# A change to a kernel

A Trainium2 kernel in raw Bass. Each change is traced through the code before it is run; then its result is given, and at the end why.

## The inputs

From the reference program:

~~~python
kernel_name = 'mk_vit_tower_cls_d1_tok_img1024_r4_6bd7bc'
~~~

The reference program's inputs, by name, type and shape:

~~~text
x: float32 [8, 5, 128, 128]
cls_tok: float32 [1, 1, 256]
L0_tok_W: float32 [320, 256]
L0_tok_gamma: float32 [256]
L0_attn_w_qkv: float32 [768, 256]
L0_attn_w_out: float32 [256, 256]
L0_attn_b_out: float32 [256]
L0_ffn_gamma: float32 [256]
L0_ffn_beta: float32 [256]
L0_ffn_router_w: float32 [8, 256]
L0_ffn_W1: float32 [8, 256, 1024]
L0_ffn_W2: float32 [8, 1024, 256]
~~~

## The kernel

This version passes the check below. Parts that the changes do not touch are left out, as marked.

~~~python
from contextlib import ExitStack
import concourse.bass as bass
import numpy as np
from concourse import mybir
F32 = mybir.dt.float32
BF16 = mybir.dt.bfloat16
I32 = mybir.dt.int32
ALU = mybir.AluOpType
ACT = mybir.ActivationFunctionType
AX = mybir.AxisListType
P = 128
B, C, IMG = 8, 5, 128
PATCH = 8
GRID = IMG // PATCH
D = 256
NTOK = GRID * GRID + 1
ROWS = B * NTOK
HEADS, HD = 16, 16
E, F = 8, 1024
KC = D // P
# ... lines 21 to 23 left out
TT = NTOK + 1
OC = (TT + 31) // 32 * 32
KT = TT // 3
BANK = 512
TILES = GRID
# ... lines 29 to 42 left out
def shape_tables():
# ... lines 44 to 59 left out
    valid[B:, 16] = 0
# ... lines 61 to 68 left out
class Steps:
    def __init__(self, eng, sem, apart=None):
        self.eng, self.sem, self.n, self.turn, self.apart = eng, sem, 0, 0, apart
    def done(self, ins, apart=None):
        ins.then_inc(self.sem, 1)
        self.n += 1
        wait(self.eng, self.sem, self.turn + self.n, apart or self.apart)
# ... lines 76 to 80 left out
def wait(eng, sem, value, apart=None):
    if not isinstance(value, int) or value > 0:
        eng.wait_ge(sem, value)
        if apart is not None and not isinstance(value, int):
            eng.sem_inc(apart, 1)
def vit_block(nc, x, cls_tok, tok_w, tok_gamma, w_qkv, w_out, b_out, f_gamma, f_beta, router_w, w1, w2,
# ... lines 87 to 99 left out
        def add(self, name, shape, dt=F32):
            t = at(name, shape, dt, self.end)
            self.end += size(shape, dt)
            return t
    with ctx:
        keep = Region(base[0])
        h_tok = keep.add("h_tok", [P, 17, D])
# ... lines 107 to 111 left out
        gam_t = keep.add("gam_t", [P, D])
        bout = keep.add("bout", [P, D])
        gam_f = keep.add("gam_f", [P, D])
        bet_f = keep.add("bet_f", [P, D])
        r_t = keep.add("r_t", [P, KC, E])
        bst = [keep.add(f"bst{n}", [P, 4, 6]) for n in range(2)]
        mv = [keep.add(f"mv{n}", [P, 4, 2]) for n in range(2)]
        rs = [keep.add(f"rs{n}", [P, 4]) for n in range(2)]
        nb = [keep.add(f"nb{n}", [P, 4]) for n in range(2)]
        mhalf = keep.add("mhalf", [P, 2])
        wo_t = keep.add("wo_t", [P, 4, D])
        lwt = keep.add("lwt", [P, SLOTS])
        gid = keep.add("gid", [P, SLOTS], I32)
        sid = keep.add("sid", [P, SLOTS], I32)
        eid = keep.add("eid", [1, SLOTS], I32)
        lgt = keep.add("lgt", [P, 17, E])
        unused = keep.add("unused", [P, 1])
        g_idx = keep.add("g_idx", [P, 2, 1], I32)
        s_idx = keep.add("s_idx", [P, 2, 1], I32)
        ph = Region(keep.end)
        pt = ph.add("pt", [P, 8, 3 * TT])
        wqkv_t = ph.add("wqkv_t", [P, KC, 3 * D])
        cos = ph.add("cos", [P, TT])
        sin = ph.add("sin", [P, TT])
        st = Region(keep.end)
        oa = st.add("oa", [P, 2, 4, P])
        xnt = st.add("xnt", [P, 2, KC, P])
        xn = st.add("xn", [P, 4, D])
        ut = st.add("ut", [P, 4, D])
        assert st.end <= ph.end
        at_start = ph.end
        ao = Region(at_start)
        attn_t = ao.add("attn_t", [P, 4, B * TT])
        su = Region(at_start)
        wq_raw = su.add("wq_raw", [P, 6, D])
        wo_in = su.add("wo_in", [P, KC, D])
        wo_raw = su.add("wo_raw", [P, KC, 4, 4, 32])
        r_raw = su.add("r_raw", [E, D])
        tri_f = su.add("tri_f", [P, P])
        wt = su.add("wt", [FT, 3, D])
        xs = su.add("xs", [P, 2, NFEAT])
        xt = su.add("xt", [FT, 2, 3, P])
        zs = su.add("zs", [P, 2, D])
        assert su.end <= ao.end
        ro = Region(st.end)
# ... lines 157 to 181 left out
        assert ro2.end <= st.end
        fx = Region(keep.end)
        xg = fx.add("xg", [P, 2, D])
# ... lines 185 to 187 left out
        yb = fx.add("yb", [P, 2, D])
# ... lines 189 to 192 left out
        w2_sb = wr.add("w2_sb", [P, E, F // P, D])
# ... lines 194 to 199 left out
        zt = ov.add("zt", [P, KC, B * TT])
# ... lines 201 to 220 left out
        s_ps = ctx.enter_context(nc.psum_tensor("s_ps", [P, 2 * BANK], F32))
        st_ps = [ctx.enter_context(nc.psum_tensor(f"st_ps{i}", [P, 2 * BANK], F32)) for i in range(2)]
        o_ps = ctx.enter_context(nc.psum_tensor("o_ps", [P, BANK], F32))
        m_ps = ctx.enter_context(nc.psum_tensor("m_ps", [P, BANK], F32))
        bank = [s_ps[:, 0:BANK], s_ps[:, BANK:], st_ps[0][:, 0:BANK], st_ps[0][:, BANK:],
                st_ps[1][:, 0:BANK], st_ps[1][:, BANK:], o_ps[:, :], m_ps[:, :]]
        split_rows = nc.dram_tensor("split_rows", [3, 4, P, TT], BF16).ap()
        xn_rows = nc.dram_tensor("xn_rows", [ROWS, D], F32).ap()
        acc_rows = nc.dram_tensor("acc_rows", [ROWS + P, D], F32).ap()
        def sem(name):
            return ctx.enter_context(nc.semaphore(name))
        sp_passed, pool_passed, dve_passed = sem("sp_passed"), sem("pool_passed"), sem("dve_passed")
# ... lines 233 to 262 left out
        oa_ready, op_ready, h1_ready, u_ready, xa_ready, xg_done = (
            sem("oa_ready"), sem("op_ready"), sem("h1_ready"), sem("u_ready"), sem("xa_ready"), sem("xg_done"))
        bn3_done, bn4_done = sem("bn3_done"), sem("bn4_done")
        stats3, stats4, rstd3, rstd4 = sem("stats3"), sem("stats4"), sem("rstd3"), sem("rstd4")
        base_ready, xn_ready, xn_turned, xnt_ready, lg_ready, lg_read = (
            sem("base_ready"), sem("xn_ready"), sem("xn_turned"), sem("xnt_ready"), sem("lg_ready"), sem("lg_read"))
        xn_out, acc_out = [sem("xn_out0"), sem("xn_out1")], sem("acc_out")
# ... lines 270 to 283 left out
        at_b = attn_t[:, :, :].rearrange("p g (b t) -> p g b t", t=TT)
        at_grid = at_b[:, :, :, 1:NTOK].rearrange("p g b (h w) -> p g b h w", w=GRID)
# ... lines 286 to 311 left out
        PASSES = (B - 4) // 2
        def all_turns(eng, body, step=None, per=0):
# ... lines 314 to 322 left out
            body(B - 3, 1, "loop")
            body(B - 2, 0, "short")
            body(B - 1, 1, "last")
# ... lines 326 to 328 left out
        def all_steps(eng, body, step=None, per=0):
            for s in range(STEP0):
                body(s, s % 2)
            with eng.Fori(0, STEP_PASSES, 1) as i:
                if step is not None:
                    step.enter(i, 2 * per)
                body(2 * i + STEP0, STEP0 % 2)
                body(2 * i + (STEP0 + 1), (STEP0 + 1) % 2)
                if step is not None:
                    step.leave(STEP_PASSES)
            for s in range(STEP0 + 2 * STEP_PASSES, 12):
                body(s, s % 2)
        def some(w, count=TILES):
            return not isinstance(w, int) or 0 <= w < count
        def rows(w):
            return B if isinstance(w, int) and w == TILES else P
        def pair_end(pair):
            return min(2 * pair + 2, TILES + 1) if isinstance(pair, int) else 2 * pair + 2
# ... lines 347 to 359 left out
        def _(sp):
            for b in range(B):
# ... lines 362 to 371 left out
            def store_split(bb):
                wait(sp, rot_done, 4 * (bb + 1), apart=sp_passed)
                wait(sp, stack_in, 16 * LOADS * bb)
                sp.dma_start(split_rows.rearrange("r c p t -> p r c t"), parts[:, :, :, :]).then_inc(split_out, 16)
            def load_stack(bb, par, cold):
                wait(sp, split_out, 16 * (bb + 1), apart=sp_passed)
# ... lines 378 to 404 left out
            sp.wait_ge(norm_done, PRE + 4 * B)
            sp.wait_ge(proj_ready, 4 * B)
# ... lines 407 to 410 left out
            sp.wait_ge(oa_ready, TILES + 1)
# ... lines 412 to 414 left out
            acc_b = acc_rows[0:TILES * P].rearrange("(w b h) d -> b h w d", w=GRID, b=B)
            for b in range(B):
                sp.dma_start(out[b, 1:NTOK, :].rearrange("(h w) d -> h w d", w=GRID), acc_b[b]).then_inc(out_done, 16)
            sp.dma_start(out[:, 0, :], acc_rows[TILES * P:ROWS, :]).then_inc(out_done, 16)
            sp.wait_ge(out_done, 16 * (B + 1))
        @block.gpsimd
        def _(pool):
            step = Steps(pool, pool_step, apart=pool_passed)
# ... lines 423 to 427 left out
            def rstd(n, pair, q, ready, shift):
                p, m = (B, 1) if isinstance(pair, int) and pair == TILES // 2 else (P, 2)
                sl = slice(2 * q, 2 * q + m)
                step.done(pool.tensor_scalar(rs[n][0:p, sl], mv[n][0:p, sl, 1], EPS, None, ALU.add))
                last = pool.tensor_tensor(out=rs[n][0:p, sl], in0=rs[n][0:p, sl], in1=mhalf[0:p, 0:m], op=ALU.pow)
                if shift:
                    step.done(last)
                    step.done(pool.tensor_scalar(nb[n][0:p, sl], mv[n][0:p, sl, 0], -1.0, None, ALU.mult))
                    last = pool.tensor_tensor(out=nb[n][0:p, sl], in0=nb[n][0:p, sl], in1=rs[n][0:p, sl], op=ALU.mult)
                last.then_inc(ready, 1)
                wait(pool, ready, pair + 1, apart=pool_passed)
            def tokens_step(s, q):
                if some(s - 2, 9):
                    wait(pool, stats2, s - 1, apart=pool_passed)
                    if isinstance(s, int):
                        wait(pool, z_ready, 2 * (s - 2) - 2)
                    rstd(1, s - 2, q, rstd2, True)
                for k in range(2):
                    w = 2 * s + k - 2
                    if some(w):
                        wait(pool, normed, w + 1, apart=pool_passed)
                        pool.tensor_tensor(out=h_tok[:, w, :], in0=h_tok[:, w, :], in1=gam_t[:, :],
                                           op=ALU.mult).then_inc(gamma_done, 1)
                        wait(pool, gamma_done, w + 1, apart=pool_passed)
                if some(s, 8):
                    wait(pool, stats1, s + 1, apart=pool_passed)
                    rstd(0, s, q, rstd1, False)
            all_steps(pool, tokens_step, step, 4)
            def turn_rot(bb, c):
                wait(pool, rot_in, 4 * bb + c + 1)
                s = c
                step.done(pool.tensor_tensor(out=rot2[:, s, :], in0=rot2[:, s, :], in1=sin[:, :], op=ALU.mult))
                pool.tensor_tensor(out=rot1[:, s, :], in0=rot1[:, s, :], in1=rot2[:, s, :],
                                   op=ALU.add).then_inc(x_ready, 1)
            def rest1(bb, c):
# ... lines 463 to 465 left out
                pool.tensor_tensor(out=rot2[:, s, :], in0=rot1[:, s, :], in1=parts[:, 0, c, :],
                                   op=ALU.subtract).then_inc(r_ready, 1)
            def rest2(bb, c):
                wait(pool, p2_ready, 4 * bb + c + 1)
                s = c
                pool.tensor_tensor(out=parts[:, 2, c, :], in0=rot2[:, s, :], in1=parts[:, 1, c, :],
                                   op=ALU.subtract).then_inc(rot_done, 1)
            def max_parts(bb, g):
                s = g % 2
                wait(pool, s_read, HEADS * bb + 4 * g + 4, apart=pool_passed)
                wait(pool, mt_ready, 4 * bb + g - 1, apart=pool_passed)
                step.done(pool.tensor_scalar(mneg[:, s, :, :], mx[:, s, :, :], -1.0, None, ALU.mult))
                step.done(pool.tensor_copy(mpt[:, s, :, 0, :], mneg[:, s, :, :]))
                step.done(pool.tensor_tensor(out=mres[:, :, :], in0=mneg[:, s, :, :], in1=mpt[:, s, :, 0, :], op=ALU.subtract))
                step.done(pool.tensor_copy(mpt[:, s, :, 1, :], mres[:, :, :]))
                pool.tensor_tensor(out=mpt[:, s, :, 2, :], in0=mres[:, :, :], in1=mpt[:, s, :, 1, :],
                                   op=ALU.subtract).then_inc(mp_ready, 1)
# ... lines 483 to 490 left out
                        rest1(b + 2, c)
                        if c < 3:
                            rest2(b + 2, c)
                if kind != "last":
                    max_parts(b + 1, 1)
                if mids:
                    rest2(b + 2, 3)
            pool.wait_ge(small_in, 16 * SMALL_DMAS)
            pool.tensor_scalar(vv[0:KT, :, 2, :, HD:32], vv[0:KT, :, 2, :, HD:32], tab[0:KT, T_VM:T_VM + 1], None,
                               ALU.mult).then_inc(init_done, 1)
            for bb in range(2):
                for c in range(4):
                    rest1(bb, c)
                    rest2(bb, c)
            all_turns(pool, turn, step, PER_TURN)
            def norms_step(s, q):
                if some(s, 9):
                    wait(pool, stats3, s + 1, apart=pool_passed)
# ... lines 509 to 516 stand in the diff
                        p = rows(w)
                        wait(pool, u_ready, w + 1, apart=pool_passed)
# ... lines 519 to 525 stand in the diff
                for n in (1, 2):
                    pool.tensor_tensor(out=vals[:, half, 3 + n, :], in0=vals[:, half, 2, :],
                                       in1=wpart[:, n, half].unsqueeze(2).to_broadcast([P, 17, SLOTS]),
                                       op=ALU.mult).then_inc(wv_ready, 1)
            pool.wait_ge(gid_ready, 1)
            pool.wait_ge(xn_out[0], 16 * 10)
            pool.wait_ge(xn_out[1], 16 * 9)
            pool.wait_ge(acc_out, 16 * 3)
            def gather(t, par):
                wait(pool, x_turned, t - 1)
                wait(pool, xg_in[par], 8 * (t - par), apart=pool_passed)
                step.done(pool.tensor_copy(g_idx[:, par, :], gid[:, bass.ds(t, 1)]))
                pool.indirect_dma_start(xg[:, par, :], None, xn_rows[:, :],
                                        bass.IndirectOffsetOnAxis(g_idx[:, par, :], 0)).then_inc(xg_in[par], 16)
            def scatter(t, par):
                wait(pool, y_added, 16 * t, apart=pool_passed)
                step.done(pool.tensor_copy(s_idx[:, par, :], sid[:, bass.ds(t, 1)]))
                wait(pool, y_ready, t + 1, apart=pool_passed)
# ... lines 544 to 560 left out
        def _(act):
            act.dma_start(eye[:, :], eye_in).then_inc(tok_in, 16)
            act.dma_start(gam_t[:, :], tok_gamma.unsqueeze(0).to_broadcast([P, D])).then_inc(tok_in, 16)
            act.dma_start(h_tok[0:B, 16, :], cls_tok[0].to_broadcast([B, D])).then_inc(tok_in, 16)
# ... lines 565 to 572 left out
            for dst, src in ((bout, b_out), (gam_f, f_gamma), (bet_f, f_beta)):
                act.dma_start(dst[:, :], src.unsqueeze(0).to_broadcast([P, D])).then_inc(small_in, 16)
            def copy_x(w, par):
                wait(act, tok_turned, w - 1)
                act.activation(xs[:, par, :].rearrange("p (r q) -> p r q", q=PATCH), xin[:, :, w, :],
                               ACT.Copy).then_inc(xs_ready, 1)
            def copy_h(w, par):
                wait(act, tok_proj, w + 1)
                act.activation(h_tok[:, w, :], bank[2 + par][:, 0:D], ACT.Copy).then_inc(h_raw, 1)
            def copy_zt(w, par):
                wait(act, z_turned, w + 1)
                if rows(w) == B:
                    src = bank[4 + par][:, 0:KC * B].rearrange("p (k b) -> p k b", k=KC)
                    act.activation(zt_b[:, :, :, 0], src, ACT.Copy).then_inc(zt_written, 1)
                    return
                src = bank[4 + par][:, 0:D].rearrange("p (k b h) -> p k b h", k=KC, b=B)
                for k in range(KC):
                    last = act.activation(zt_grid[:, k, :, :, w], src[:, k, :, :], ACT.Copy)
                last.then_inc(zt_written, 1)
            def make_z(w, k, q):
                p, slot = rows(w), 2 * q + k
                act.activation(zs[0:p, k, :], h_tok[0:p, w, :], ACT.Identity, bias=nb[1][0:p, slot:slot + 1],
                               scale=rs[1][0:p, slot:slot + 1]).then_inc(z_ready, 1)
            def tokens_step(s, q):
                if some(s - 3, 9):
                    wait(act, rstd2, s - 2)
                for k in range(2):
                    if some(2 * s + k - 6, TILES + 1):
                        make_z(2 * s + k - 6, k, 1 - q)
                for k in range(2):
                    w = 2 * s + k
                    if some(w + 2):
                        copy_x(w + 2, k)
                    if some(w):
                        copy_h(w, k)
                for k in range(2):
                    if some(2 * s + k - 6, TILES + 1):
# ... lines 610 to 612 left out
            all_steps(act, tokens_step)
            def part1(bb, c):
# ... lines 615 to 617 left out
                act.activation(parts[:, 0, c, :], rot1[:, c, :], ACT.Copy).then_inc(p1_ready, 1)
            def part2(bb, c):
                wait(act, r_ready, 4 * bb + c + 1)
                act.activation(parts[:, 1, c, :], rot2[:, c, :], ACT.Copy).then_inc(p2_ready, 1)
            def copy_z(bb):
                wait(act, v_ready, 3 * bb)
                act.activation(zb[:, :, :], zt_b[:, :, bb, :], ACT.Copy).then_inc(zb_ready, 1)
            def copy_v(bb, par, t):
# ... lines 626 to 628 left out
                src = m_ps[0:KT, 0:D].rearrange("p (h i) -> p h i", i=HD)
                scale = tab[0:KT, T_VM:T_VM + 1] if t == 2 else 1.0
                act.activation(dst, src, ACT.Copy, scale=scale).then_inc(v_written, 1)
            def copy_mt(bb, g):
                wait(act, mt_ready, 4 * bb + g + 1)
                act.activation(mtb[:, g % 2, :], m_ps[0:12, :].bitcast(BF16)[:, 0:TT], ACT.Copy).then_inc(mt_copied, 1)
            def copy_ob(bb, g):
                wait(act, ob_ready, 4 * bb + g + 1)
                act.activation(at_b[:, g, bb, :], ob[:, 0:TT], ACT.Copy).then_inc(norm_done, 1)
# ... lines 638 to 661 left out
                        if j == 13:
                            copy_mt(b + 1, 0)
                    if kind in ("first", "loop") and j == 15:
                        copy_z(b + 2)
            act.wait_ge(init_done, INIT)
            act.wait_ge(zt_done, 1)
            act.wait_ge(pt_cleared, 1)
            act.sem_inc(exp_done, PRE)
            copy_z(0)
            for bb in range(2):
                for c in range(4):
                    part1(bb, c)
                    part2(bb, c)
                if bb == 0:
                    for t in range(3):
                        copy_v(0, 0, t)
            all_turns(act, turn)
            copy_ob(B - 1, 2)
            copy_ob(B - 1, 3)
            def copy_oa(w, par):
                wait(act, op_ready, w - 1)
                if rows(w) == B:
                    act.activation(oa[:, par, :, 0:B], at_b[:, :, :, 0], ACT.Copy).then_inc(oa_ready, 1)
                else:
                    for g in range(4):
                        last = act.activation(oa[:, par, g, :].rearrange("p (b h) -> p b h", b=B),
                                              at_grid[:, g, :, :, w], ACT.Copy)
                    last.then_inc(oa_ready, 1)
            def norm(dst, src, n, slot, p):
                return act.activation(dst, src, ACT.Identity, bias=nb[n][0:p, slot:slot + 1],
                                      scale=rs[n][0:p, slot:slot + 1])
            def norms_step(s, q):
                for k in range(2):
                    if some(2 * s + k + 1, TILES + 1):
                        copy_oa(2 * s + k + 1, 1 - k)
                for k in range(2):
                    w = 2 * s + k - 2
                    if some(w, TILES + 1):
# ... lines 700 to 712 stand in the diff
                        p, slot = rows(w), 2 * (1 - q) + k
                        wait(act, xn_turned, w + 1)
                        act.dma_start(xn_rows[bass.ds(w * P, p), :], xn[0:p, slot, :]).then_inc(xn_out[k], 16)
                        act.activation(xnt[:, k, :, 0:p], bank[2 + k][:, 0:KC * p].rearrange("p (k q) -> p k q", k=KC),
                                       ACT.Copy).then_inc(xnt_ready, 1)
            act.wait_ge(norm_done, PRE + 4 * B)
            for k in range(2):
                act.sem_inc(xn_out[k], 16)
            copy_oa(0, 0)
            all_steps(act, norms_step)
            act.wait_ge(base_ready, TILES + 1)
            act.dma_start(acc_rows[0:TILES * P].rearrange("(w p) d -> p w d", p=P), h_tok[:, 0:TILES, :]).then_inc(acc_out, 16)
            act.dma_start(acc_rows[TILES * P:ROWS, :], h_tok[0:B, TILES, :]).then_inc(acc_out, 16)
            act.dma_start(acc_rows[ROWS:ROWS + P, :], h_tok[:, 0, :]).then_inc(acc_out, 16)
            act.wait_ge(ro_d, 1)
            act.activation(prob[:, :, :], tmp8[:, :, :], ACT.Exp, scale=1.0 / TEMP).then_inc(ex_ready, 1)
            act.activation(unused[:, :], tab[:, 0:1], ACT.Silu)
            def copy_xgt(t, par):
                wait(act, x_turned, t + 1)
                act.activation(xgt[:, par, :, :], bank[4][:, 0:D].rearrange("p (k q) -> p k q", k=KC),
                               ACT.Copy).then_inc(xgt_ready, 1)
            def silu(t, par):
                wait(act, g2_ready, t - 1)
                for half in range(2):
                    wait(act, g1_ready, 2 * t + half + 1)
                    act.activation(ht[:, par, half * 4:half * 4 + 4, :],
                                   bank[2 * par + half].rearrange("p (c q) -> p c q", c=4), ACT.Silu).then_inc(silu_done, 1)
            act.wait_ge(list_ready, 1)
# ... lines 741 to 746 left out
        def _(dve):
# ... lines 748 to 750 left out
            def setup_qkv():
                dve.wait_ge(raw_in, 16 * RAW_DMAS)
                for n in range(3):
                    dve.wait_ge(setup_ready, n + 1)
                    dve.tensor_copy(wqkv_t[:, :, 2 * n * P:(2 * n + 2) * P].rearrange("p k (o q) -> p o k q", o=2),
                                    bank[6 + n % 2].rearrange("p (o k q) -> p o k q", o=2, k=KC)).then_inc(setup_read, 1)
            def setup_out():
# ... lines 758 to 761 left out
                for n in range(2):
                    dve.wait_ge(setup_ready, n + 4)
                    dve.tensor_copy(wo_t[:, 2 * n:2 * n + 2, :].rearrange("p g d -> p (g d)"),
                                    bank[n]).then_inc(setup_read, 1)
                dve.wait_ge(setup_ready, 6)
                dve.tensor_copy(r_t[:, :, :], bank[0][:, 0:KC * E].rearrange("p (k e) -> p k e", k=KC)).then_inc(setup_read, 1)
            dve.wait_ge(tok_in, 16 * TOK_DMAS)
            dve.tensor_copy(eyeb[:, :], eye[:, :]).then_inc(raw_ready, 1)
            def copy_xt(w, par):
                wait(dve, tok_turned, w + 1)
                wait(dve, tok_proj, w - 1)
                dve.tensor_copy(xt[:, par, :, :], bank[par][0:FT, 0:3 * P].rearrange("p (c q) -> p c q", c=3)).then_inc(xt_ready, 1)
            def moments(n, pair, q, bn_done, ready):
                wait(dve, bn_done, pair_end(pair), apart=dve_passed)
                for k in range(2):
                    if some(2 * pair + k, TILES + 1):
                        p = rows(2 * pair + k)
                        last = dve.bn_aggr(mv[n][0:p, 2 * q + k, :], bst[n][0:p, 2 * q + k, :])
                last.then_inc(ready, 1)
            def tokens_step(s, q):
                if some(2 * s + 1):
                    copy_xt(2 * s + 1, 1)
                for k in range(2):
                    w = 2 * s + k - 4
                    if some(w, TILES + 1):
                        p = rows(w)
                        wait(dve, gamma_done, w + 1 if p == P else TILES, apart=dve_passed)
                        if p == B:
                            wait(dve, rstd2, s - 3)
                        dve.bn_stats(bst[1][0:p, 2 * q + k, :], h_tok[0:p, w, :]).then_inc(bn2_done, 1)
                if some(s - 2, 9):
                    moments(1, s - 2, q, bn2_done, stats2)
                for k in range(2):
                    w, slot = 2 * s + k - 2, 2 * (1 - q) + k
                    if some(w):
                        wait(dve, rstd1, s)
                        dve.tensor_scalar(h_tok[:, w, :], h_tok[:, w, :], mv[0][:, slot, 0:1], rs[0][:, slot:slot + 1],
                                          ALU.subtract, ALU.mult).then_inc(normed, 1)
                for k in range(2):
                    w = 2 * s + k
                    if some(w):
                        wait(dve, h_raw, w + 1, apart=dve_passed)
                        dve.bn_stats(bst[0][:, 2 * q + k, :], h_tok[:, w, :]).then_inc(bn1_done, 1)
                        if k == 0 and some(w + 2):
                            copy_xt(w + 2, 0)
                if some(s, 8):
                    moments(0, s, q, bn1_done, stats1)
# ... lines 809 to 811 left out
            all_steps(dve, tokens_step)
            dve.wait_ge(xs_ready, TILES)
            dve.memset(qs[SPLIT:P, :, :, :], 0.0).then_inc(qs_cleared, 1)
            dve.wait_ge(zt_written, TILES + 1)
# ... lines 816 to 818 left out
            def rotate(bb, c):
                wait(dve, proj_ready, 4 * bb + c + 1)
                wait(dve, rot_done, 4 * (bb - 1) + c + 1, apart=dve_passed)
                dve.stream_shuffle(rot2[:, c, :], m_ps[:, 0:TT], ROTATE)
                dve.tensor_tensor(out=rot1[:, c, :], in0=m_ps[:, 0:TT], in1=cos[:, :], op=ALU.mult).then_inc(rot_in, 1)
# ... lines 824 to 831 left out
            def normal(bb, g, stage):
# ... lines 833 to 838 left out
                elif stage == 2:
                    step.done(dve.tensor_tensor(out=oq_b[:, :, 0:HD], in0=ot_b[:, :, 0:HD],
                                                in1=rec[:, :].unsqueeze(2).to_broadcast([P, OC // 32, HD]),
                                                op=ALU.mult))
# ... lines 843 to 863 left out
            dve.memset(o_ps[:, D:OC], 1.0).then_inc(o_cleared, 1)
# ... lines 865 to 867 left out
            for bb in range(2):
                for i in range(6):
                    n = 4 * bb + i
                    if i < 4:
                        src = bank[FIRST_BANKS[bb][i]][:, 0:TT]
# ... lines 873 to 875 left out
                        dve.tensor_tensor(out=rot1[:, i, :], in0=src, in1=cos[:, :], op=ALU.mult).then_inc(rot_in, 1)
                    if 1 <= i < 5:
                        dve.wait_ge(turned0, n)
                        dve.tensor_tensor(out=rot2[:, i - 1, :], in0=rot2[:, i - 1, :], in1=sin[:, :],
                                          op=ALU.mult).then_inc(sined0, 1)
                    if i >= 2:
                        dve.wait_ge(sined0, n - 1)
                        dve.wait_ge(rot_in, n - 1)
                        dve.tensor_tensor(out=rot1[:, i - 2, :], in0=rot1[:, i - 2, :], in1=rot2[:, i - 2, :],
                                          op=ALU.add).then_inc(x_ready, 1)
            dve.tensor_tensor(out=h_tok[:, 0:TILES, :], in0=h_tok[:, 0:TILES, :],
                              in1=bout[:, :].unsqueeze(1).to_broadcast([P, TILES, D]),
                              op=ALU.add).then_inc(bias_added, 1)
            dve.tensor_tensor(out=h_tok[0:B, 16, :], in0=h_tok[0:B, 16, :], in1=bout[0:B, :],
                              op=ALU.add).then_inc(bias_added, 1)
            setup_out()
            all_turns(dve, turn, step, 8)
            for g in (2, 3):
                for stage in range(4):
# ... lines 895 to 900 stand in the diff
                        wait(dve, op_ready, w + 1)
                        dve.tensor_tensor(out=h_tok[0:p, w, :], in0=bank[k][0:p, 0:D], in1=h_tok[0:p, w, :],
                                          op=ALU.add).then_inc(h1_ready, 1)
# ... lines 904 to 934 stand in the diff
                        p = rows(w)
                        wait(dve, lg_ready, w + 1)
                        dve.tensor_copy(lgt[0:p, w, :], bank[4 + k][0:p, 0:E]).then_inc(lg_read, 1)
            dve.sem_inc(lg_read, PRE)
            dve.wait_ge(bias_added, 2)
            all_steps(dve, norms_step)
            def b17(ap):
                return ap.unsqueeze(2).to_broadcast([P, 17, E])
            desc = tab[:, T_DESC:T_DESC + E].unsqueeze(1).to_broadcast([P, 17, E])
            dve.wait_ge(lg_read, PRE + TILES + 1)
            step.done(dve.tensor_reduce(out=col[0][:, :], in_=lgt[:, :, :], op=ALU.max, axis=AX.X))
            dve.tensor_tensor(out=tmp8[:, :, :], in0=lgt[:, :, :], in1=b17(col[0][:, :]), op=ALU.subtract).then_inc(ro_d, 1)
            dve.wait_ge(ex_ready, 1)
            step.done(dve.tensor_reduce(out=col[0][:, :], in_=prob[:, :, :], op=ALU.add, axis=AX.X))
            step.done(dve.reciprocal(col[1][:, :], col[0][:, :]))
            step.done(dve.tensor_tensor(out=prob[:, :, :], in0=prob[:, :, :], in1=b17(col[1][:, :]), op=ALU.mult))
            for k in range(2):
                step.done(dve.tensor_reduce(out=topw[:, k, :], in_=prob[:, :, :], op=ALU.max, axis=AX.X))
                step.done(dve.tensor_tensor(out=tmp8[:, :, :], in0=prob[:, :, :], in1=b17(topw[:, k, :]), op=ALU.is_equal))
                step.done(dve.tensor_tensor(out=tmp8[:, :, :], in0=tmp8[:, :, :], in1=desc, op=ALU.mult))
                step.done(dve.tensor_reduce(out=col[0][:, :], in_=tmp8[:, :, :], op=ALU.max, axis=AX.X))
                step.done(dve.tensor_tensor(out=sel[k][:, :, :], in0=desc, in1=b17(col[0][:, :]), op=ALU.is_equal))
                if k == 0:
                    step.done(dve.scalar_tensor_tensor(out=prob[:, :, :], in0=sel[0][:, :, :], scalar=-4.0,
                                                       in1=prob[:, :, :], op0=ALU.mult, op1=ALU.add))
            step.done(dve.tensor_tensor(out=tmp8[:, :, :], in0=sel[0][:, :, :], in1=sel[1][:, :, :], op=ALU.add))
            dve.tensor_tensor(out=mask[:, :, :], in0=tmp8[:, :, :], in1=b17(tab[:, T_VALID:T_VALID + 17]),
                              op=ALU.mult).then_inc(mask_ready, 1)
            tw = topw[:, :, :].rearrange("p k t -> p (k t)")
            step.done(dve.tensor_copy(wpart[:, 0, :], tw))
            step.done(dve.tensor_tensor(out=wres[:, :], in0=tw, in1=wpart[:, 0, :], op=ALU.subtract))
            step.done(dve.tensor_copy(wpart[:, 1, :], wres[:, :]))
            step.done(dve.tensor_tensor(out=wpart[:, 2, :], in0=wres[:, :], in1=wpart[:, 1, :], op=ALU.subtract))
            dve.wait_ge(rank_ready, 2)
            step.done(dve.tensor_copy(tot[:, :, :], bank[1][:, 0:17 * E].rearrange("p (t e) -> p e t", e=E)))
            step.done(dve.tensor_tensor_scan(cum[:, :, :].rearrange("p e t -> p (e t)"), tab[:, T_RESET:T_END],
                                             tot[:, :, :].rearrange("p e t -> p (e t)"), 0.0, ALU.mult, ALU.add))
            step.done(dve.tensor_tensor(out=tot[:, :, :], in0=cum[:, :, :], in1=tot[:, :, :], op=ALU.subtract))
# ... lines 973 to 975 left out
            step.done(dve.tensor_tensor_scan(ntl[:, 1, :], tab[:, T_VALID:T_VALID + E], ntl[:, 0, :], 0.0, ALU.mult, ALU.add))
            step.done(dve.tensor_tensor(out=ntl[:, 2, :], in0=ntl[:, 1, :], in1=ntl[:, 0, :], op=ALU.subtract))
            step.done(dve.tensor_scalar(ntl[:, 2, :], ntl[:, 2, :], float(P), None, ALU.mult))
            step.done(dve.tensor_tensor(out=posn[:, :, :], in0=bank[0][:, 0:17 * E].rearrange("p (t e) -> p t e", e=E),
# ... lines 980 to 982 left out
            for k in range(2):
                step.done(dve.tensor_tensor(out=tmp8[:, :, :], in0=posn[:, :, :], in1=sel[k][:, :, :], op=ALU.mult))
# ... lines 985 to 993 left out
            dve.wait_ge(xn_out[0], 16 * 10)
            dve.wait_ge(xn_out[1], 16 * 9)
            for k in range(2):
# ... lines 997 to 1001 left out
                for n, src in ((0, tab[:, T_IDHI:T_IDHI + 17]), (1, tab[:, T_IDLO:T_IDLO + 17]), (3, wpart[:, 0, half])):
                    dve.tensor_tensor(out=vals[:, half, n, :], in0=vals[:, half, 2, :], in1=b17n(src, SLOTS), op=ALU.mult)
# ... lines 1004 to 1011 left out
            step.done(dve.tensor_copy(lst[:, :, :], bank[2][:, 0:6 * SLOTS].rearrange("p (v s) -> p v s", v=6)))
            step.done(dve.scalar_tensor_tensor(out=lst[:, 0, :], in0=lst[:, 0, :], scalar=float(P), in1=lst[:, 1, :],
                                               op0=ALU.mult, op1=ALU.add))
# ... lines 1015 to 1017 left out
            step.done(dve.tensor_scalar(lst[:, 2, :], lst[:, 2, :], -1.0, 1.0, ALU.mult, ALU.add))
            step.done(dve.scalar_tensor_tensor(out=lst[:, 0, :], in0=lst[:, 2, :], scalar=tab[:, T_DUMMY:T_DUMMY + 1],
                                               in1=lst[:, 0, :], op0=ALU.mult, op1=ALU.add))
# ... lines 1021 to 1026 left out
            def scale_y(t, par):
                wait(dve, g2_ready, t + 1)
                wait(dve, y_added, 16 * (t - 1))
                dve.tensor_scalar(yb[:, par, :], bank[5 + par][:, 0:D], lwt[:, bass.ds(t, 1)], None, ALU.mult).then_inc(y_ready, 1)
# ... lines 1031 to 1039 left out
        def _(pe):
            def mm(out_, lhs, rhs, start, stop):
                return pe.matmul(out_, lhs, rhs, start=start, stop=stop)
            def setup_qkv():
                pe.wait_ge(raw_in, 16 * RAW_DMAS)
                for n in range(3):
                    wait(pe, setup_read, n - 1)
                    for a in range(2):
                        for k in range(KC):
                            c0 = (2 * a + k) * P
                            last = pe.transpose(bank[6 + n % 2][:, c0:c0 + P], wq_raw[:, 2 * n + a, k * P:(k + 1) * P], eye[:, :])
                    last.then_inc(setup_ready, 1)
            def setup_out():
                pe.wait_ge(raw_ready, 3)
                for n in range(2):
                    for a in range(2):
                        for o in range(KC):
                            c0 = (2 * a + o) * P
                            last = pe.transpose(bank[n][:, c0:c0 + P],
# ... lines 1059 to 1061 left out
                for k in range(KC):
                    last = pe.transpose(bank[0][:, k * E:(k + 1) * E], r_raw[:, k * P:(k + 1) * P], eye[0:E, 0:E])
                last.then_inc(setup_ready, 1)
                pe.wait_ge(setup_read, 6)
            def turn_x(w, par):
                wait(pe, xs_ready, w + 1)
                wait(pe, xt_ready, w - 1)
                for c in range(3):
                    last = pe.transpose(bank[par][0:FT, c * P:(c + 1) * P], xs[:, par, CUT[c]:CUT[c] + FT], eye[:, :])
                last.then_inc(tok_turned, 1)
            def project(w, par):
                wait(pe, xt_ready, w + 1)
                wait(pe, h_raw, w - 1)
                for c in range(3):
                    last = mm(bank[2 + par][:, 0:D], xt[:, par, c, :], wt[:, c, :], c == 0, c == 2)
                last.then_inc(tok_proj, 1)
            def turn_z(w, par, p=P):
                wait(pe, z_ready, w + 1)
                for k in range(KC):
                    last = pe.transpose(bank[4 + par][:, k * p:(k + 1) * p], zs[0:p, par, k * P:(k + 1) * P], eye[0:p, 0:p])
                last.then_inc(z_turned, 1)
            def tokens_step(s, q):
                for k in range(2):
                    w = 2 * s + k
                    if some(w + 1):
                        turn_x(w + 1, 1 - k)
                    if some(w):
                        project(w, k)
                    if some(w - 6, TILES + 1):
                        turn_z(w - 6, k, rows(w - 6))
# ... lines 1092 to 1095 left out
            all_steps(pe, tokens_step)
            def wide(ps, lhs, rhs):
                for t in range(3):
                    l = lhs(t)
                    if t == 1:
                        a = BANK - TT
                        mm(ps[0:KT, TT:BANK], l, rhs[:, 0:a], True, True)
                        mm(ps[0:KT, BANK:2 * TT], l, rhs[:, a:TT], True, True)
                    else:
                        last = mm(ps[0:KT, t * TT:(t + 1) * TT], l, rhs, True, True)
# ... lines 1106 to 1117 left out
            def weigh(bb, par, g, t):
# ... lines 1119 to 1123 left out
                for j in range(4):
                    h = 4 * g + j
                    last = mm(o_ps[32 * j:32 * j + 32, 0:TT], vv[:, par, t, h, :],
# ... lines 1127 to 1129 left out
            def misc(use, prev):
# ... lines 1131 to 1133 left out
                if what == "p":
                    for k in range(KC):
                        last = mm(m_ps[:, 0:TT], wqkv_t[:, k, n_ * P:(n_ + 1) * P], zt_b[:, k, bb, :], k == 0, k == KC - 1)
                    last.then_inc(proj_ready, 1)
                elif what == "v":
                    wait(pe, zb_ready, bb + 1)
                    for k in range(KC):
                        last = mm(m_ps[0:KT, 0:D], zb[:, k, n_ * KT:(n_ + 1) * KT], wqkv_t[:, k, 2 * D:3 * D], k == 0, k == KC - 1)
# ... lines 1142 to 1168 left out
            pe.wait_ge(o_cleared, 1)
            for bb in range(2):
                for c in range(4):
                    for k in range(KC):
                        last = mm(bank[FIRST_BANKS[bb][c]][:, 0:TT], wqkv_t[:, k, c * P:(c + 1) * P], zt_b[:, k, bb, :],
                                  k == 0, k == KC - 1)
                    last.then_inc(proj_ready, 1)
            prev = (0, "p", 1, 3)
            for t in range(3):
                use = (0, "v", 0, t)
                misc(use, prev)
                prev = use
            setup_out()
            pe.wait_ge(init_done, INIT)
            pe.wait_ge(qs_cleared, 1)
            pe.sem_inc(pv_done, PRE)
            all_turns(pe, turn)
            for t in range(3):
                weigh(B - 1, 1, 3, t)
            def out_project(w, par, p=P):
                wait(pe, oa_ready, w + 1)
                wait(pe, h1_ready, w - 1)
                for g2 in range(4):
                    last = mm(bank[par][0:p, 0:D], oa[:, par, g2, 0:p], wo_t[:, g2, :], g2 == 0, g2 == 3)
                last.then_inc(op_ready, 1)
            def turn_xn(w, par, slot, p):
                wait(pe, xn_ready, w + 1)
                for k in range(KC):
                    last = pe.transpose(bank[2 + par][:, k * p:(k + 1) * p], xn[0:p, slot, k * P:(k + 1) * P], eye[0:p, 0:p])
                last.then_inc(xn_turned, 1)
            def logits(w, par, p=P):
                wait(pe, xnt_ready, w + 1)
                wait(pe, lg_read, PRE + w - 1)
                for k in range(KC):
                    last = mm(bank[4 + par][0:p, 0:E], xnt[:, par, k, 0:p], r_t[:, k, :], k == 0, k == KC - 1)
                last.then_inc(lg_ready, 1)
            def norms_step(s, q):
                for k in range(2):
                    w = 2 * s + k
                    if some(w - 6, TILES + 1):
                        turn_xn(w - 6, k, 2 * (1 - q) + k, rows(w - 6))
                    if some(w, TILES + 1):
                        out_project(w, k, rows(w))
                for k in range(2):
                    if some(2 * s + k - 6, TILES + 1):
                        logits(2 * s + k - 6, k, rows(2 * s + k - 6))
            pe.wait_ge(norm_done, PRE + 4 * B)
            all_steps(pe, norms_step)
            pe.wait_ge(mask_ready, 1)
            flat = mask[:, :, :].rearrange("p t e -> p (t e)")
            mm(bank[0][:, 0:17 * E], trib[:, :], flat, True, True).then_inc(rank_ready, 1)
            mm(bank[1][:, 0:17 * E], onesb[:, :], flat, True, True).then_inc(rank_ready, 1)
            for c in range(34):
                if c % 17 == 0:
                    pe.wait_ge(oh_ready, c // 17 + 1)
                    pe.wait_ge(wv_ready, 2 * (c // 17 + 1))
                last = mm(bank[2][:, 0:6 * SLOTS], ohp[:, c, :], vals[:, c, :, :].rearrange("p v s -> p (v s)"), c == 0, c == 33)
            last.then_inc(list_ready, 1)
            def turn_g(t, par):
                wait(pe, xg_in[par], 8 * (t - par) + 16)
                wait(pe, xgt_ready, t)
                for k in range(KC):
                    last = pe.transpose(bank[4][:, k * P:(k + 1) * P], xg[:, par, k * P:(k + 1) * P], eye[:, :])
                last.then_inc(x_turned, 1)
            def gemm1(t, par):
                wait(pe, xgt_ready, t + 1)
                wait(pe, w1_ready, KC * (t + 1))
                for half in range(2):
                    wait(pe, silu_done, 2 * t - 3 + half)
                    for c in range(4):
                        for k in range(KC):
                            f0 = (half * 4 + c) * P
                            last = mm(bank[2 * par + half][:, c * P:(c + 1) * P], w1c[:, par, k, f0:f0 + P],
                                      xgt[:, par, k, :], k == 0, k == KC - 1)
                    last.then_inc(g1_ready, 1)
            def gemm2(t, par, e):
                wait(pe, y_ready, t - 1)
                for c in range(F // P):
                    if c % 4 == 0:
                        wait(pe, silu_done, 2 * t + c // 4 + 1)
                    last = mm(bank[5 + par][:, 0:D], ht[:, par, c, :], w2_sb[:, e, c, :], c == 0, c == F // P - 1)
# ... lines 1250 to 1267 left out
def kernel(x, cls_tok, L0_tok_W, L0_tok_gamma, L0_attn_w_qkv, L0_attn_w_out, L0_attn_b_out, L0_ffn_gamma,
# ... lines 1269 to 1278 left out
    args["out"] = nc.dram_tensor("out", (B, NTOK, D), F32, kind="ExternalOutput").ap()
# ... lines 1280 to 1282 left out
~~~

## The check

Each version is built for the chip and then run in the instruction-level simulator with its race detector on. The run must end, and the outputs must be finite and agree with the reference within bounds. A version can fail by a data race, a semaphore race, a deadlock, NaN or inf, wrong values, a read of memory that it has not written, or a refusal by the build. The simulator fills memory that was never written with NaN and refuses most reads of bytes that still belong to an earlier tile.

## Change 1, to the kernel above

~~~diff
--- before.py
+++ after.py
@@ -509,8 +509,7 @@
                     rstd(0, s, q, rstd3, True)
                 if some(s - 1, 9):
                     wait(pool, stats4, s, apart=pool_passed)
-                    wait(pool, xa_ready, 2 * (s - 1) - 2, apart=pool_passed)
-                    rstd(1, s - 1, 1 - q, rstd4, True)
+                    rstd(1, s - 1, 1 - q, rstd4, False)
                 for k in range(2):
                     w = 2 * s + k - 2
                     if some(w, TILES + 1):
@@ -519,7 +518,7 @@
                         pool.tensor_tensor(out=h_tok[0:p, w, :], in0=h_tok[0:p, w, :], in1=ut[0:p, 2 * (1 - q) + k, :],
                                            op=ALU.add).then_inc(base_ready, 1)
                         wait(pool, base_ready, w + 1, apart=pool_passed)
-            all_steps(pool, norms_step, step, 6)
+            all_steps(pool, norms_step, step, 4)
             for k in range(2):
                 half = slice(17 * k, 17 * k + 17)
                 pool.wait_ge(wp_ready, k + 1)
@@ -700,13 +699,6 @@
                         p, slot = rows(w), 2 * (1 - q) + k
                         wait(act, rstd3, s)
                         norm(ut[0:p, slot, :], h_tok[0:p, w, :], 0, slot, p).then_inc(u_ready, 1)
-                for k in range(2):
-                    w = 2 * s + k - 4
-                    if some(w, TILES + 1):
-                        p, slot = rows(w), 2 * q + k
-                        wait(act, rstd4, s - 1)
-                        wait(act, xn_out[k], 8 * (w - k))
-                        norm(xn[0:p, slot, :], ut[0:p, slot, :], 1, slot, p).then_inc(xa_ready, 1)
                 for k in range(2):
                     w = 2 * s + k - 6
                     if some(w, TILES + 1):
@@ -895,6 +887,14 @@
                     normal(B - 1, g, stage)
             def norms_step(s, q):
                 for k in range(2):
+                    w, slot = 2 * s + k - 2, 2 * (1 - q) + k
+                    if some(w, TILES + 1):
+                        p = rows(w)
+                        wait(dve, u_ready, w + 1, apart=dve_passed)
+                        dve.bn_stats(bst[1][0:p, slot, :], ut[0:p, slot, :]).then_inc(bn4_done, 1)
+                if some(s - 1, 9):
+                    moments(1, s - 1, 1 - q, bn4_done, stats4)
+                for k in range(2):
                     w = 2 * s + k
                     if some(w, TILES + 1):
                         p = rows(w)
@@ -904,31 +904,24 @@
                     w, slot = 2 * s + k - 4, 2 * q + k
                     if some(w, TILES + 1):
                         p = rows(w)
-                        wait(dve, xa_ready, w + 1)
-                        dve.tensor_tensor(out=xn[0:p, slot, :], in0=xn[0:p, slot, :], in1=gam_f[0:p, :],
-                                          op=ALU.mult).then_inc(xg_done, 1)
+                        wait(dve, xn_out[k], 8 * (w - k))
+                        dve.wait_ge(stats4, s - 1)
+                        dve.scalar_tensor_tensor(out=xn[0:p, slot, :], in0=ut[0:p, slot, :], scalar=mv[1][0:p, slot, 0:1],
+                                                 in1=gam_f[0:p, :], op0=ALU.subtract, op1=ALU.mult).then_inc(xg_done, 1)
                     w = 2 * s + k
                     if some(w, TILES + 1):
                         p = rows(w)
                         wait(dve, h1_ready, w + 1, apart=dve_passed)
                         dve.bn_stats(bst[0][0:p, 2 * q + k, :], h_tok[0:p, w, :]).then_inc(bn3_done, 1)
-                if some(s, 9):
-                    moments(0, s, q, bn3_done, stats3)
-                for k in range(2):
-                    w, slot = 2 * s + k - 2, 2 * (1 - q) + k
-                    if some(w, TILES + 1):
-                        p = rows(w)
-                        wait(dve, u_ready, w + 1, apart=dve_passed)
-                        dve.bn_stats(bst[1][0:p, slot, :], ut[0:p, slot, :]).then_inc(bn4_done, 1)
-                if some(s - 1, 9):
-                    moments(1, s - 1, 1 - q, bn4_done, stats4)
-                for k in range(2):
                     w, slot = 2 * s + k - 4, 2 * q + k
                     if some(w, TILES + 1):
                         p = rows(w)
                         wait(dve, xg_done, w + 1)
-                        dve.tensor_tensor(out=xn[0:p, slot, :], in0=xn[0:p, slot, :], in1=bet_f[0:p, :],
-                                          op=ALU.add).then_inc(xn_ready, 1)
+                        wait(dve, rstd4, s - 1)
+                        dve.scalar_tensor_tensor(out=xn[0:p, slot, :], in0=xn[0:p, slot, :], scalar=rs[1][0:p, slot:slot + 1],
+                                                 in1=bet_f[0:p, :], op0=ALU.mult, op1=ALU.add).then_inc(xn_ready, 1)
+                if some(s, 9):
+                    moments(0, s, q, bn3_done, stats3)
                 for k in range(2):
                     w = 2 * s + k - 6
                     if some(w, TILES + 1):
~~~

### Trace

1. The diff, hunk by hunk.
- Pool `norms_step`: drops the `xa_ready` wait; `rstd(1, ..., rstd4, False)` no longer writes `nb[1]`.
- Pool `all_steps`: `per` goes from 6 to 4.
- ACT: the `xn` norm block goes, with its waits on `rstd4` and `xn_out[k]` and its increment of `xa_ready`.
- DVE, head: `bn_stats` into `bst[1]` and `moments(1, ...)` move to the front of the step.
- DVE, middle: `xn = (ut - mean) * gam_f`, after waits on `xn_out[k]` and `stats4`; then `xn = xn * rs[1] + bet_f`, after `xg_done` and `rstd4`. `moments(0, ...)` moves behind them.

2. Step count on Pool. `rstd` with shift calls `step.done` three times, without shift once. 3 + 1 = 4, which matches `per=4`. Closed.

3. Arithmetic and operands. The first op gives (ut - mean)*gamma, the second multiplies by rstd and adds beta, which is the same layer norm. The scalars are [p,1] fp32 slices in SBUF, and every operand starts at partition 0. `rs[1]` is written by Pool for pair s-2 at step s-1 and `rstd4 >= s-1` covers it. `mv[1]` for pair s-2 gives `stats4` = s-1, which is waited for. Both are legal and written in time.

4. Is `ut` overwritten too early? ACT at step s writes pair s-1 over pair s-3. DVE now reads pair s-3 at step s-1. ACT waits for `rstd3 >= s`, which needs `stats3 >= s`, from `moments(0, s-1)` at the end of DVE step s-1. Before that, DVE waited for `xg_done` on both tiles of pair s-3. Last case: tile 16 goes to slot 0 at ACT step 9; tile 12 was read at DVE step 8, ahead of `stats3` = 9. Closed by `wait(dve, xg_done, w + 1)` placed before `moments(0, ...)`.

5. Is `mv[1]` or `bst[1]` reused too early? `moments(1, s-1)` at DVE step s writes the slot of pair s-3. Pool's read of it came before `rstd4` = s-2, waited for at DVE step s-1; DVE's own read is covered by `xg_done` at step s-1. `bst[1]` of pair s-3 was read before `stats4` = s-2, also waited for at step s-1. Both are ordered.

6. Is `rs[1]` reused too early, now that the `xa_ready` wait is gone? Pool step s writes pair s-1 over pair s-3, which the second DVE op read at step s-1. For s = 4: PE ran `turn_xn` on tiles 2 and 3 (pair 1) after `xn_ready` 3 and 4, before the projections of tiles 8 and 9. DVE waits for `op_ready` 10 before `stats3` = 5, and Pool waits for that.
At s = 9 Pool's step itself has only the wait `stats4 >= 9` ahead of the write: tile 16 overwrites slot 0, read for tile 12 at DVE step 8. That read precedes the signalling `bn_aggr` in DVE's queue. The Trainium skill's DVE page says the next op does not start until the pipe is empty (one that is not held starts earlier), and its PSUM page calls that queue strict FIFO. The warning there concerns read-after-write on the same engine, while this is a finished read ahead of another engine's write. The stream_shuffle before the `rot_in` increment leans on the same order. No fault follows.

7. Can it deadlock? At step s DVE's head needs `u_ready` of pair s-1, from ACT after `rstd3 >= s`, from DVE step s-1. ACT's `copy_oa(2s+2)` needs `op_ready` 2s+1, from PE's projection of tile 2s, which needs `xn_ready` of tile 2s-6 (DVE step s-1) and `h1_ready` 2s-1 (DVE step s-1). DVE's `rstd4 >= s-1` comes from Pool step s-1. The awaited `xn_out` count comes from ACT step s-1. No cycle appears.

8. The moved wait on `xn_out[k]`. ACT preloads 16. Write i as the pair index of a tile, i = (w-k)/2. The DMA of pair i raises the count by 16, up to 16(i+2). DVE at step s writes pair i = s-2 and waits for 8(w-k) = 16(s-2), which is the preload plus pairs 0 to s-4.
- s = 2: value 0, skipped where it is a Python integer.
- s = 3: value 16, met by the preload, which ACT issues before any of these DMAs.
- s = 4: value 32, meant to be the preload plus DMA 0.
- s = 9, k = 0: value 112, meant to be the preload plus DMAs 0 to 5.

9. Which DMAs can be in flight at that wait? Before the change ACT itself waited at step s, ahead of its block `w = 2 * s + k - 6`, so pair s-3's DMA was not issued until pair s-4's had landed. That wait is gone from ACT. ACT step s now does `copy_oa`, waits for `rstd3 >= s`, waits for `xn_turned`, and issues the DMA of pair s-3.

10. Does anything else hold pair s-3's DMA back until pair s-4's has completed? `rstd3 >= s` comes from DVE step s-1, which waited for `xn_out[k] >= 16(s-3)`, covering DMAs up to pair s-5 only. `xn_turned` for pair s-3 needs `xn_ready` from DVE step s-1, giving the same bound. `op_ready` adds nothing about DMA completion. For s = 4, k = 0: ACT issues DMA 0 (tile 0) at step 3 and DMA 1 (tile 2) at step 4, while the last relevant `xn_out` wait was for 16, the preload.

11. Could DVE have passed its wait before DMA 1 is issued? PE's `turn_xn(2)` precedes `out_project(8)`, and DVE waits for `op_ready` 10 before its `xn_out` wait at step 4. ACT is therefore free to issue DMA 1 while DVE stands before the wait for 32. Nothing that ACT does up to issuing DMA 1 depends on DVE passing it.

12. Consequence. With both in flight, 16 preload plus some increments of DMA 0 plus some of DMA 1 can reach 32 while DMA 0 is unfinished. The Trainium skill's DMA page states that two DMAs in flight on one semaphore can satisfy a wait before the earlier has landed, and that completion is not FIFO per issuing engine. DVE would then write `xn` slot 0 for tile 4 while DMA 0 may still read slot 0. Splitting `xn_out` by k does not help: both DMAs have the same k.

13. The closing waits `16 * 10` and `16 * 9` need every increment (16 + 9*16 and 16 + 8*16), so they stay sound. `lgt`, `xnt` and the PE banks keep their waits. Lines that set STEP0 and the loop count are left out; the race holds for unrolled and looped steps alike.

14. Weighing. Values, slots, counts and progress hold. The fault is the moved `xn_out[k]` wait: increments of two unordered DMAs can meet it, from DVE step 4 on. The data race on `xn` follows from that ambiguous wait, so the semaphore race should be the first report. A pass would need the simulator to take DMAs of one queue as completing in order. The forecast is a semaphore race.

Verdict before the run: it fails with a semaphore race (chance of passing: 12 in 100).

### Result

The version failed with a semaphore race.

~~~text
SemaphoreRace: DVE (I-4394) waits for semaphore $183 xn_out0 >= 32, which can be met by Activation (I-2889) (incremented it to 32) and also by Activation (I-2997) (incremented it to 48): on hardware the wait may pass after either.
~~~

## Trying a fix

Steps 10 to 12 found it: I-4394 waits for `xn_out0` >= 32, I-2889 is likely DMA 0 (to 32), and I-2997 DMA 1 (to 48). A repair must order each DMA after its predecessor's landing; waiting on ACT, before the issue, keeps both fused DVE operations.

~~~diff
--- before.py
+++ after.py
@@ -705,4 +705,5 @@
                         p, slot = rows(w), 2 * (1 - q) + k
                         wait(act, xn_turned, w + 1)
+                        wait(act, xn_out[k], 8 * (w - k) + 16)
                         act.dma_start(xn_rows[bass.ds(w * P, p), :], xn[0:p, slot, :]).then_inc(xn_out[k], 16)
                         act.activation(xnt[:, k, :, 0:p], bank[2 + k][:, 0:KC * p].rearrange("p (k q) -> p k q", k=KC),
~~~

For pair i the new wait asks for 16(i + 1): the preload plus pairs 0 to i - 1, all issued earlier, so it cannot deadlock. DMA 1's increments now follow DMA 0's, which makes DVE's wait for 32 safe. Both closing totals stay 160 and 144. The remaining risk is a hidden fault in the reuse of `rs[1]` at step 9, which rests on DVE queue order, or in a left-out line; both look small. Chance of passing: 88 in 100.

The patched version passed the check.

The pass bears out the cause, and the patch cures it: each store of one k now waits for the one before it, as before the change, when only the last store of each k (tiles 16 and 15) did not wait. That gives up the overlap of two such stores. A semaphore for each of the four `xn` slots would allow it, at more waits and new totals, so "A repair must order each DMA after its predecessor's landing" above is too strict. The reuse of `rs[1]` at step 9 drew no report, which does not prove it on a chip, where the patched version was not run.

## Why change 1 failed

A wait must not be reachable through an increment ordered neither after that wait nor after the increments that it counts. The checker's message shows this rule; the DMA page of the Trainium skill gives the hardware ground, up to 16 engines that finish independently. Before the change ACT's own `wait(act, xn_out[k], 8 * (w - k))` supplied the order. A chip could store wrong rows (not run).

The trace in hindsight. The forecast before the run was right. Steps 8 to 12 decided it.

Step 11 is false in "DVE waits for `op_ready` 10 before its `xn_out` wait at step 4". The hunk numbering puts the `xn` block in the same `for k` loop, so at k = 0 DVE has waited only for `op_ready` 9. Its conclusion stands, since `turn_xn(2)` precedes `out_project(8)`, which supplies 9.

Step 9 is false for the last store of each k in "so pair s-3's DMA was not issued until pair s-4's had landed". For tile 15 at step 10 and tile 16 at step 11, `w = 2 * s + k - 4` was already past 16, so ACT skipped its `xn_out[k]` wait. DVE's waits do not need that order, and the closing waits ask for every increment.

To carry over. When a wait on a DMA completion semaphore moves to another engine, check whether it also kept the issuing engine from starting the next DMA on that semaphore. If so, the next DMA must still be issued after that wait has passed or after the DMAs that it counts have landed, or it needs a semaphore of its own, or the wait must need every increment in flight, as the closing waits do.
